# A change to a kernel

A Trainium2 kernel in raw Bass. Each change is traced through the code before it is run; then its result is given, and at the end why.

## The inputs

From the reference program:

~~~python
kernel_name = 'mk_gnn_resnorm_d1_gnn_r32_ce6c53'
~~~

The reference program's inputs, by name, type and shape:

~~~text
x: float32 [3125, 128]
src: int32 [53125]
dst: int32 [53125]
edge_attr_64: float32 [53125, 64]
L0_gnn_u: float32 [1, 4]
L0_gnn_W1: float32 [192, 128]
L0_gnn_b1: float32 [128]
L0_gnn_g1: float32 [128]
L0_gnn_be1: float32 [128]
L0_gnn_W2: float32 [256, 256]
L0_gnn_b2: float32 [256]
L0_gnn_g2: float32 [256]
L0_gnn_be2: float32 [256]
L0_gnn_Wl: float32 [256, 128]
L0_gnn_bl: float32 [128]
~~~

## The kernel

This version passes the check below. Parts that the changes do not touch are left out, as marked.

~~~python
from contextlib import ExitStack
import concourse.bass as bass
from concourse import mybir
F32 = mybir.dt.float32
BF16 = mybir.dt.bfloat16
I32 = mybir.dt.int32
ALU = mybir.AluOpType
ACT = mybir.ActivationFunctionType
AX_X = mybir.AxisListType.X
P = 128
EPS = 1e-5
TINY = 1e-20
TILES = 4
GROUP = TILES * P
U = 4
KEEP = 3
WIN = 64
# ... lines 18 to 36 stand in the diff
    assert NAGG >= N + WIN and NI % 2 == 0
    CH = 4 * PN
    CHUNKS = [(c, min(CH, N - c)) for c in range(0, N, CH)]
    NC = len(CHUNKS)
    DVE_MEAN = 2
    DVE_RELU = 4
    BATCH = [(t, min(4, NT - t)) for t in range(0, NT, 4)]
# ... lines 44 to 50 stand in the diff
    ctx = ExitStack()
    with ctx:
        def sb(name, shape, dt=F32):
            return ctx.enter_context(nc.sbuf_tensor(name, shape, dt))
        def pb(name, shape):
            return ctx.enter_context(nc.psum_tensor(name, shape, F32))
        def sem(name):
            return ctx.enter_context(nc.semaphore(name))
        GF = TILES * F
        res = sb("res", [P, NI * KEEP * GF])
        work = sb("work", [P, 6, GF])
        away = work[:, 0, :]
        sq = work[:, 4:6, :]
# ... lines 64 to 71 stand in the diff
        agg = sb("agg", [P, NAGG])
        cnt = sb("cnt", [P, NAGG])
        srci = sb("srci", [P, TILES, NG], I32)
        loc = sb("loc", [P, TILES, NG])
        basei = sb("basei", [1, NG], I32)
        ident = sb("ident", [P, P])
        w1x = sb("w1x", [P, F])
        w1e = sb("w1e", [P, 2, F])
        iota = sb("iota", [P, WIN])
        ones = sb("ones", [P, 1])
        onesb = sb("onesb", [P, P], BF16)
        epsc = sb("epsc", [P, 1])
        col = sb("col", [P, 24])
        cntc = sb("cntc", [P, NT])
        rowc = sb("rowc", [1, 4])
        rowi = sb("rowi", [1, 4], I32)
# ... lines 88 to 94 stand in the diff
        wsum = srci[:, :, :].rearrange("p j g -> p (j g)").bitcast(F32)[:, 0:U * WIN].rearrange(
            "p (q w) -> p q w", q=U)
        giota = hotb[:, :, :].rearrange("p q w -> p (q w)").bitcast(F32)
        at = NI * KEEP * GF
        def tail(n):
            nonlocal at
# ... lines 101 to 111 stand in the diff
        sgn = tail(F)
        gbc = tail(F)
        near = 0
# ... lines 115 to 118 left out
        h2 = head(H2 * N)
        xn = head(NT * F)
        w2 = head(H2 * P)
        wl = head(H2 * F)
        blr = head(F)
        zo = head(NT * F)
        h2r = head(H2 * N)
        z = head(NT * F)
# ... lines 127 to 129 left out
        bs3 = head(NT * 6)
        mv3 = head(NT * 2)
        rs3 = head(NT)
        nm3 = head(NT)
# ... lines 134 to 145 stand in the diff
        psS = pb("psS", [P, 512])
        psX = pb("psX", [P, 512])
        psA = [psH[0], psH[1], psC[0], psC[1]]
        negu = psX[:, 0:F].unsqueeze(1).broadcast_to([P, TILES, F])
        BANK = [psT[0], psT[1], psS] + psA
# ... lines 151 to 158 stand in the diff
        s_wsgn = sem("w1_signed")
        s_dv = sem("dve_chain")
# ... lines 161 to 180 stand in the diff
        h_ready = sem("h_ready")
        sq_ready = sem("sq_ready")
        h_summed = sem("h_summed")
# ... lines 184 to 187 left out
        cnt_ps = sem("cnt_psum_ready")
# ... lines 189 to 240 left out
        C_SUM, C_G, C_BE, C_B1, C_M, C_Q, C_V, C_SD, C_R, C_S, C_T, C_U, C_AG, C_NU = range(14)
        k2 = col[:, 14:20]
        def c(i, n=1):
            return col[:, i:i + n]
# ... lines 245 to 252 left out
        def first(i, q, back_by):
            return isinstance(i, int) and U * i + q < back_by
        def normalise(act, b, zv, zov):
            t0, n = BATCH[b]
# ... lines 257 to 260 left out
        def counts_out(q):
            q.dma_start(cntc[0:PN, :], cnt[0:1, 0:N]).then_inc(s_cc, 16)
        def counts_to_dram(q):
            q.wait_ge(s_rc, 2)
            q.dma_start(rc_dram.rearrange("(p t) -> p t", t=NT), cntc[0:PN, :]).then_inc(s_rcd, 16)
# ... lines 266 to 271 left out
        def invert_counts(dve):
# ... lines 273 to 275 left out
            dve.reciprocal(cntc[0:PN, :], cntc[0:PN, :]).then_inc(s_rc, 1)
        def general(dve, resg):
# ... lines 278 to 282 left out
            dve.wait_ge(hot_saved, 16 * NI)
# ... lines 284 to 286 left out
            dve.tensor_tensor(loc[:, :, :], loc[:, :, :],
                              psT[0][:, 0:NG].unsqueeze(1).broadcast_to([P, TILES, NG]), ALU.add).then_inc(g_iota, 1)
            with dve.Fori(0, NI) as i:
                for q in range(U):
# ... lines 291 to 297 left out
                    with dve.Fori(0, NB) as b:
                        dve.wait_ge(g_iota, (NB + 1) * g + b + 2)
                        for j in range(TILES):
                            last = dve.tensor_scalar(ghot[:, j * WIDE:(j + 1) * WIDE], now,
                                                     loc[:, j, bass.ds(g, 1)], None, ALU.is_equal)
                        last.then_inc(g_hot, 1)
                        dve.wait_ge(g_hot, NB * g + b + 1)
                        dve.tensor_scalar(now, now, float(WIDE), None, ALU.add).then_inc(g_iota, 1)
                        dve.wait_ge(g_summed, NB * g + b + 1)
                        a = agg[:, bass.ds(b * WIDE, WIDE)]
                        n = cnt[:, bass.ds(b * WIDE, WIDE)]
                        dve.tensor_tensor(a, a, psH[0][:, 0:WIDE], ALU.add)
                        dve.tensor_tensor(n, n, psH[1][:, 0:WIDE], ALU.add).then_inc(g_added, 1)
                        dve.wait_ge(g_added, NB * g + b + 1)
            none = res[:, NI * KEEP * GF - NAGG:NI * KEEP * GF]
# ... lines 313 to 315 left out
            dve.tensor_scalar(none, none, c(C_U), -1.0, ALU.mult, ALU.mult).then_inc(g_added, 1)
            dve.wait_ge(g_added, NB * NG + 2)
            dve.tensor_tensor(agg[:, :], agg[:, :], none, ALU.add)
            invert_counts(dve)
            dve.drain().then_inc(sums_over, 1)
# ... lines 321 to 332 stand in the diff
            sp.dma_start(w2x, W2[0:F, :]).then_inc(s_cols, 16)
            for k, v in ((C_G, g1), (C_BE, be1), (C_B1, b1)):
                sp.dma_start(c(k), v.rearrange("(p a) -> p a", a=1)).then_inc(s_cols, 16)
# ... lines 336 to 348 stand in the diff
            done = 0
            for part in YSAVES:
                t, n = part[0][0], sum(w for _, w in part)
                done += len(part)
# ... lines 353 to 384 stand in the diff
            wide = sp.value_load(rowi[0:1, 0:1], min_val=0, max_val=N)
            def load_hot(i, par):
                sp.dma_start((hotb, hotb2)[par][:, :, :].rearrange("p q w -> p (q w)"),
                             hot_dram[bass.ds(i, 1), :, :].rearrange("a p w -> (a p) w")
                             ).then_inc(hot_back[par], 16)
            def load_back(i):
# ... lines 391 to 394 left out
                sp.dma_start(resg(i, 0), spill[bass.ds(i + 1, 1), :, :].rearrange("a p f -> (a p) f")
                             ).then_inc(reload, 16)
            h2v = h2.rearrange("p (h t c) -> p h t c", h=H2, t=NT)
            xnv2 = xn[0:PN, :].rearrange("p (t f) -> p t f", t=NT)
# ... lines 399 to 405 stand in the diff
                        sp.dma_start(xnv2[a:b, bass.ds(k * XTP, XTP), :],
                                     x[bass.ds(k * XTP * PN, XTP * PN), :].rearrange("(t p) f -> p t f", p=PN)[a:b]
                                     ).then_inc(s_nodein, 16)
# ... lines 409 to 415 stand in the diff
                                 x[RCN * XTP * PN:N, :].rearrange("(t p) f -> p t f", p=PN)[a:b]).then_inc(s_nodein, 16)
            def load_weights():
                sp.dma_start(w2, W2[F:2 * F, :]).then_inc(s_nodein, 16)
                sp.dma_start(wl.rearrange("p (k c) -> p k c", k=H2), Wl.rearrange("(k p) c -> p k c", k=H2)
                             ).then_inc(s_nodein, 16)
                sp.dma_start(blr[0:PN, :], bl.partition_broadcast(PN)).then_inc(s_nodein, 16)
            with sp.If(wide < WIN):
# ... lines 423 to 446 left out
            with sp.Else():
# ... lines 448 to 458 left out
                with sp.Fori(0, RCN) as k:
# ... lines 460 to 464 left out
            zov = zo[0:PN, :].rearrange("p (t f) -> p t f", t=NT)
            for b, (t, n) in enumerate(BATCH):
                sp.wait_ge(s_zo, t + n)
                for c0, c1 in CUTS:
                    sp.dma_start(ov[c0:c1, t:t + n, :], zov[c0:c1, t:t + n, :]).then_inc(s_out, 16)
# ... lines 470 to 477 stand in the diff
                               pattern=[[-1, P]], channel_multiplier=1).then_inc(s_ident, 1)
            pool.memset(zeros, 0.0).then_inc(s_zr, 1)
            pool.iota(iota[:, :], [[1, WIN]], base=0, channel_multiplier=0,
                      allow_small_or_imprecise_dtypes=True)
            pool.memset(onesb[:, :], 1.0)
            pool.memset(ones[:, :], 1.0)
            pool.memset(epsc[:, :], EPS)
            pool.drain().then_inc(s_set, 1)
            def gather_x(q):
                rows = slot(0, q)
# ... lines 488 to 494 stand in the diff
                if i >= 2:
                    pool.wait_ge(h_ready, g - U + 1)
                if q == KEEP and i:
# ... lines 498 to 512 stand in the diff
            pool.wait_ge(s_idx, 1)
            for i in range(NI):
                for q in range(EARLY if i == 0 else 0, U):
                    gather(i, q)
            def add_window(i, q):
                g = U * i + q
                base = nc.values_load(basei[0:1, bass.ds(g, 1)], engines=(mybir.EngineType.Pool,), min_val=0,
                                      max_val=N, skip_runtime_bounds_check_because="dst holds node numbers")
                pool.wait_ge(wsum_ready, g + 1)
                if not first(i, q, 1):
                    pool.wait_ge(agg_added, g)
                w = agg[:, bass.ds(base, WIN)]
                pool.tensor_tensor(w, w, wsum[:, q, :], ALU.add).then_inc(agg_added, 1)
            wide = pool.value_load(rowi[0:1, 0:1], min_val=0, max_val=N)
            pool.wait_ge(agg_set, 2)
            pool.wait_ge(u_negated, 1)
            pool.tensor_scalar(agg[:, :], agg[:, :], c(C_NU), None, ALU.mult).then_inc(agg_set, 1)
            pool.wait_ge(agg_set, 3)
            with pool.If(wide < WIN):
# ... lines 532 to 534 left out
                with pool.Fori(1, NI // 2) as k:
# ... lines 536 to 542 left out
            for c0, cw in CHUNKS[DVE_MEAN:]:
                pool.tensor_tensor(agg[:, c0:c0 + cw], agg[:, c0:c0 + cw], cnt[:, c0:c0 + cw], ALU.mult
                                   ).then_inc(s_meanp, 1)
# ... lines 546 to 580 stand in the diff
                    last = pe.matmul(psH[b % 2][0:PN, t * F:(t + 1) * F], xtv[:, t0 + t, :], w1x[:, :],
                                     start=True, stop=True)
                last.then_inc(s_yps, 1)
            pe.wait_ge(s_idx, 1)
            pe.wait_ge(s_set, 1)
# ... lines 586 to 612 stand in the diff
                        pe.wait_ge(xg_copied, q - 1)
                    for j in range(TILES):
                        last = pe.transpose(psC[q % 2][:, j * P:(j + 1) * P], slot(0, q)[:, j * F:(j + 1) * F],
# ... lines 616 to 626 stand in the diff
                    for j in range(TILES):
                        last = pe.matmul(psH[q % 2][:, j * F:(j + 1) * F], xgt[q % 2][:, j * P:(j + 1) * P], w1x[:, :],
# ... lines 629 to 646 stand in the diff
                counts(i)
            turn_first(0)
            for q in range(U):
                if q < U - 1:
# ... lines 651 to 659 stand in the diff
            last.then_inc(s_folded, 1)
            pe.wait_ge(s_uin, 1)
            pe.matmul(psX[:, 0:F], work[:, 3, F:2 * F], work[:, 3, 0:F], start=True, stop=True).then_inc(s_ups, 1)
            wide = pe.value_load(rowi[0:1, 0:1], min_val=0, max_val=N)
            def window_sum(i, q):
# ... lines 665 to 667 left out
                if not first(i, q, 4):
                    pe.wait_ge(wsum_ready, g - 3)
                for j in range(TILES):
                    n = min(WIN + BEYOND, (TILES - j) * WIN)
                    last = pe.matmul(psA[q][:, 0:n], mx[:, q, j * F:(j + 1) * F], hotf[:, q, j * WIN:j * WIN + n],
                                     start=(j == 0), stop=(j == TILES - 1))
                last.then_inc(summed, 1)
# ... lines 675 to 681 left out
            with pe.Else():
# ... lines 683 to 685 left out
                with pe.Fori(0, NG) as g:
                    with pe.Fori(0, NB) as b:
# ... lines 688 to 692 left out
                        for j in range(TILES):
                            last = pe.matmul(psH[1][:, 0:WIDE], work[:, 3, F:2 * F],
                                             ghot[:, j * WIDE:(j + 1) * WIDE], start=(j == 0), stop=(j == TILES - 1))
                        last.then_inc(g_summed, 1)
            pe.wait_ge(s_w2s, 1)
            for h in range(H2):
                last = pe.matmul(psX[:, 2 * F + h:2 * F + h + 1], w2[:, h * P:(h + 1) * P], c(C_U), start=True,
                                 stop=True)
            last.then_inc(s_w2s, 1)
# ... lines 702 to 720 left out
            assert len(BATCH) <= len(BANK)
            for b, (t0, n) in enumerate(BATCH):
                pe.wait_ge(s_h2r, b + 1 if b < DVE_RELU else H2 * (b + 1) - DVE_RELU)
                pe.wait_ge(s_h2rd, min(b + 1, DVE_RELU))
                for t in range(n):
                    o = BANK[b][0:PN, t * F:(t + 1) * F]
                    for h in range(H2):
                        n0 = h * N + (t0 + t) * PN
                        last = pe.matmul(o, h2r[:, n0:n0 + PN], wl[:, h * F:(h + 1) * F], start=False,
                                         stop=(t == n - 1 and h == H2 - 1))
                last.then_inc(s_ops, 1)
                if 1 <= b < len(BATCH) - 3:
# ... lines 733 to 757 stand in the diff
                    act.wait_ge(prod_ready, q - 1)
                act.activation(xgt[q % 2], psC[q % 2][:, :], ACT.Copy).then_inc(xg_copied, 1)
            def squares(i, q):
                g = U * i + q
                act.wait_ge(h_ready, g + 1)
                if q == KEEP:
                    act.dma_start(spill[bass.ds(i, 1), :, :].rearrange("a p f -> (a p) f"), away).then_inc(spilled, 16)
                elif q == KEEP - 1:
                    act.wait_ge(hotb_ready, U * i + U)
                    act.dma_start(hot_dram[bass.ds(i, 1), :, :].rearrange("a p w -> (a p) w"),
                                  hotb[:, :, :].rearrange("p q w -> p (q w)")).then_inc(hot_saved, 16)
# ... lines 769 to 804 stand in the diff
            act.wait_ge(s_bn1, 4)
            act.activation(c(C_SD), c(C_V), ACT.Sqrt).then_inc(s_sqrt1, 1)
            mark_edgeless(1)
            wide = act.value_load(rowi[0:1, 0:1], min_val=0, max_val=N)
            def hot_rows(i, q, par, uses):
# ... lines 810 to 812 left out
                if not first(i, q, 4):
                    act.wait_ge(summed, g - 3)
                act.activation(hotf[:, q, :], (hotb, hotb2)[par][:, q, :], ACT.Copy).then_inc(hotf_ready, 1)
            def window_out(i, q):
                g = U * i + q
                act.wait_ge(summed, g + 1)
                if not first(i, q, 4):
                    act.wait_ge(agg_added, g - 3)
                act.activation(wsum[:, q, :], psA[q][:, 0:WIN], ACT.Copy).then_inc(wsum_ready, 1)
# ... lines 822 to 828 left out
            act.wait_ge(prod_ready, NG)
# ... lines 830 to 837 left out
            for n, (c0, cw) in enumerate(CHUNKS):
                act.wait_ge(s_h2, H2 * (n + 1))
# ... lines 840 to 859 left out
            for b, (t0, n) in enumerate(BATCH):
                act.wait_ge(s_rag, b + 1)
                act.activation(rs3[0:PN, t0:t0 + n], m3[:, t0:t0 + n, 1], ACT.Sqrt, bias=epsc[0:PN, :]
# ... lines 863 to 865 left out
            normalise(act, len(BATCH) - 1, zv, zov)
        @block.vector
        def _(dve):
            chain = [0]
            def link(ins):
                chain[0] += 1
                ins.then_inc(s_dv, 1)
                dve.wait_ge(s_dv, chain[0])
            dve.memset(w1e[:, :, :], 0.0).then_inc(s_w, 1)
            dve.memset(cnt[:, :], 0.0)
            dve.wait_ge(s_w1x, 32)
# ... lines 877 to 909 stand in the diff
            dve.memset(col[:, C_M:C_M + 1], 0.0).then_inc(s_idx, 1)
            def onehot_b(i, q):
                g = U * i + q
                if q == 0 and not (isinstance(i, int) and i == 0):
                    dve.wait_ge(cnt_ps, i)
                    dve.wait_ge(hot_saved, 16 * i)
                dve.tensor_tensor(hotb[:, q, :].rearrange("p (j w) -> p j w", j=TILES),
                                  iota[:, :].unsqueeze(1).broadcast_to([P, TILES, WIN]),
                                  loc[:, :, bass.ds(g, 1)].broadcast_to([P, TILES, WIN]), ALU.is_equal).then_inc(hotb_ready, 1)
# ... lines 919 to 926 stand in the diff
                        dve.wait_ge(cnt_added, g)
                    w = cnt[:, bass.ds(bases[q], WIN)]
                    dve.tensor_tensor(w, w, psC[0][:, q * WIN:(q + 1) * WIN], ALU.add).then_inc(cnt_added, 1)
            def make_h(i, q):
                g = U * i + q
                dve.wait_ge(prod_ready, g + 1)
                if isinstance(i, int) and i == 0 and q < EARLY:
                    dve.tensor_copy(slot(i, q), psH[q % 2][:, :]).then_inc(h_ready, 1)
                    return
                dve.wait_ge(gathered[q], 64 * i if q < EARLY else 64 * (i + 1))
                dve.tensor_tensor(slot(i, q), psH[q % 2][:, :], slot(i, q), ALU.add).then_inc(h_ready, 1)
            def sum_h(i, q):
                g = U * i + q
                dve.wait_ge(h_ready, g + 1)
                if not first(i, q, 1):
                    dve.wait_ge(h_summed, g)
                dve.tensor_tensor(psS[:, :], slot(i, q), psS[:, :], ALU.add).then_inc(h_summed, 1)
            def sum_sq(i, q):
# ... lines 945 to 948 left out
                dve.tensor_tensor(psX[:, :], sq[:, q % 2, :], psX[:, :], ALU.add).then_inc(sq_summed, 1)
# ... lines 950 to 952 left out
            def edge_step(i):
                for q in range(U):
                    if isinstance(i, int) and U * i + q == NG - 1:
                        add_counts(i)
                    make_h(i, q)
                    if q < U - 1:
                        onehot_b(i, q + 1)
                    elif not (isinstance(i, int) and i == NI - 1):
                        onehot_b(i + 1, 0)
                    sum_h(i, q)
                    if q == 1 and not (isinstance(i, int) and i == 0):
                        add_counts(i - 1)
                    if isinstance(i, int) and U * i + q == NG - 1:
                        dve.wait_ge(h_summed, NG)
                        dve.wait_ge(sq_summed, NG - 1)
                        fold(0, psS)
# ... lines 969 to 984 stand in the diff
            edge_step(NI - 1)
            dve.wait_ge(sq_summed, NG)
            fold(1, psX)
# ... lines 988 to 993 left out
            bn(dve.tensor_scalar(c(C_M, 2), psT[0][:, 0:2], 1.0 / E, None, ALU.mult))
            bn(dve.tensor_tensor(c(C_V), c(C_M), c(C_M), ALU.mult))
            bn(dve.tensor_tensor(c(C_V), c(C_Q), c(C_V), ALU.subtract))
            bn(dve.tensor_scalar(c(C_V), c(C_V), 0.0, EPS, ALU.max, ALU.add))
            bn(dve.tensor_tensor(c(C_M), c(C_M), c(C_B1), ALU.add))
            bn(dve.tensor_tensor(c(C_M), c(C_B1), c(C_M), ALU.subtract))
# ... lines 1000 to 1002 left out
            dve.wait_ge(spilled, 16 * NI)
            dve.tensor_scalar(work[:, 3, 0:F], ident[:, :], c(C_U), -1.0, ALU.mult, ALU.mult)
            dve.memset(work[:, 3, F:2 * F], 1.0).then_inc(s_uin, 1)
            dve.tensor_scalar(c(C_NU), c(C_U), -1.0, None, ALU.mult).then_inc(u_negated, 1)
# ... lines 1007 to 1032 left out
            dve.tensor_scalar(w2, w2, c(C_S), None, ALU.mult).then_inc(s_w2s, 1)
# ... lines 1034 to 1039 left out
            for n, (c0, cw) in enumerate(CHUNKS):
                for h in range(H2):
# ... lines 1042 to 1044 left out
                    dve.tensor_tensor(hc, BANK[k % len(BANK)][:, 0:cw], hc, ALU.add).then_inc(s_h2, 1)
                dve.wait_ge(s_h2, H2 * n + 1)
# ... lines 1047 to 1068 left out
            for h in range(H2):
                last = dve.scalar_tensor_tensor(out=colh[:, 12 + h:13 + h], in0=colh[:, 14 + h:15 + h],
# ... lines 1071 to 1073 left out
            dve.wait_ge(s_h2, NC * H2)
            for k in range(DVE_RELU + 1):
                for part, n in ((0, k), (1, k - 1)):
# ... lines 1077 to 1083 left out
                    else:
                        dve.wait_ge(s_h2n, n + 1)
                        dve.tensor_scalar(h2r[:, N + c0:N + c0 + cw], hc, 0.0, None, ALU.max).then_inc(s_h2rd, 1)
# ... lines 1087 to 1089 left out
            def out_relu(b):
                t0, n = BATCH[b]
                dve.wait_ge(s_ops, b + 1)
                dve.scalar_tensor_tensor(out=z[0:PN, t0 * F:(t0 + n) * F], in0=BANK[b][0:PN, 0:n * F], scalar=0.0,
                                         in1=xn[0:PN, t0 * F:(t0 + n) * F], op0=ALU.max, op1=ALU.add).then_inc(s_z, 1)
            def row_stats(b):
                t0, n = BATCH[b]
# ... lines 1097 to 1100 left out
            def join_stats(b):
                t0, n = BATCH[b]
# ... lines 1103 to 1106 left out
            def rstd(b):
                t0, n = BATCH[b]
                dve.wait_ge(s_sqrt3, b + 1)
                dve.reciprocal(rs3[0:PN, t0:t0 + n], rs3[0:PN, t0:t0 + n]).then_inc(s_rs, 1)
            def shift(b):
                t0, n = BATCH[b]
                dve.wait_ge(s_rs, b + 1)
                dve.scalar_tensor_tensor(out=nm3[0:PN, t0:t0 + n], in0=m3[:, t0:t0 + n, 0], scalar=-1.0,
                                         in1=rs3[0:PN, t0:t0 + n], op0=ALU.mult, op1=ALU.mult).then_inc(s_ln, 1)
            NBT = len(BATCH)
# ... lines 1117 to 1123 left out
_INS = ['x', 'src', 'dst', 'edge_attr_64', 'L0_gnn_W1', 'L0_gnn_b1', 'L0_gnn_g1', 'L0_gnn_be1', 'L0_gnn_W2',
        'L0_gnn_b2', 'L0_gnn_g2', 'L0_gnn_be2', 'L0_gnn_Wl', 'L0_gnn_bl']
def kernel(**inputs):
    import numpy as np
    import concourse.bacc as bacc
# ... lines 1129 to 1140 stand in the diff
~~~

## The check

Each version is built for the chip and then run in the instruction-level simulator with its race detector on. The run must end, and the outputs must be finite and agree with the reference within bounds. A version can fail by a data race, a semaphore race, a deadlock, NaN or inf, wrong values, a read of memory that it has not written, or a refusal by the build. The simulator fills memory that was never written with NaN and refuses most reads of bytes that still belong to an earlier tile.

## Change 1, to the kernel above

~~~diff
--- before.py
+++ after.py
@@ -18,19 +18,15 @@
 BEYOND = 64
 WIDE = 256
 EARLY = 3
-def gnn_kernel(nc, x, src, dst, ea, W1, b1, g1, be1, W2, b2, g2, be2, Wl, bl, out):
+def gnn_kernel(nc, E, x, xt, src, dst, dst_rows, ea, W1, b1, g1, be1, W2, b2, g2, be2, Wl, bl, out):
     N, F = x.shape
-    E, FE = ea.shape
+    NG, FE = ea.shape[0], ea.shape[1] // 2
     H2 = W2.shape[1] // P
     NT = 25
     PN = N // NT
-    NG = (E + GROUP - 1) // GROUP
     NI = NG // U
     assert F == P and FE * 2 == P and NT * PN == N and NG == NI * U and H2 == 2
-    LAST = E - (NG - 1) * GROUP
-    LP = LAST // TILES
-    LR = LAST - LP * TILES
-    PAD = N
+    assert (NG - 1) * GROUP < E <= NG * GROUP
     YROWS = 25 * P
     NB = (N + WIDE) // WIDE
     NAGG = NB * WIDE
@@ -44,7 +40,7 @@
     XLOADS = [BATCH[0:1], BATCH[1:2], BATCH[2:4], BATCH[4:]]
     YSAVES = [BATCH[0:2], BATCH[2:4], BATCH[4:6], BATCH[6:]]
     ytab = nc.dram_tensor("ytab", (YROWS, F), F32, kind="Internal").ap()
-    h2x_dram = nc.dram_tensor("h2x_dram", (NT, P, H2 * PN), F32, kind="Internal").ap()
+    h2x_dram = nc.dram_tensor("h2x_dram", (P, H2, N), F32, kind="Internal").ap()
     spill = nc.dram_tensor("spill", (NI, P, TILES * F), F32, kind="Internal").ap()
     rc_dram = nc.dram_tensor("rc_dram", (N,), F32, kind="Internal").ap()
     hot_dram = nc.dram_tensor("hot_dram", (NI, P, U * TILES * WIN), BF16, kind="Internal").ap()
@@ -64,8 +60,7 @@
         mx = work[:, 0:4, :]
         back = work[:, 4, :]
         work2 = sb("work2", [P, 4, TILES * WIN])
-        ear = work2[:, 0:2, :]
-        eat = work2[:, 2:4, :]
+        eat = work2
         hotf = work2
         hotb = sb("hotb", [P, U, TILES * WIN], BF16)
         hotb2 = work[:, 5, :].bitcast(BF16).rearrange("p (q w) -> p q w", q=U)
@@ -88,7 +83,6 @@
         RCN = NI // 2 - 5
         XTP = NT // RCN
         CUTS = [(0, PN // 16 * 16), (PN // 16 * 16, PN)]
-        ROWS = [(0, (NG - 1) // 16 * 16), ((NG - 1) // 16 * 16, NG - 1)]
         NODEIN = 16 * ((H2 + len(CUTS)) * (RCN + 1) + 3 + 3 * H2)
         TAB = 16 * (len(CUTS) * len(YSAVES) + 1)
         ghot = work2[:, :, :].rearrange("p q w -> p (q w)")
@@ -101,11 +95,10 @@
             at -= n
             return res[:, at:at + n]
         xt0 = tail(N)
-        xn0 = tail(NT * F)
         ysb = tail(NT * F)
-        srow = tail(GROUP)
+        dsti = tail(TILES * NG)
         drow = tail(GROUP)
-        srowf = tail(GROUP)
+        drowb = tail(P)
         drowf = tail(GROUP)
         rowst = tail(4)
         zeros = tail(F)
@@ -134,12 +127,14 @@
         colh = head(16)
         mv2 = head(2 * H2)
         assert H2 * N + NT * F + (H2 + H2 + 1) * P <= 9 * KEEP * GF and near <= (NI - 3) * KEEP * GF
+        XP = 20
+        XW = XP * NT
+        XN = PN // XP
+        XLAST = (PN - XN * XP) * NT
         w2x = agg[:, 0:H2 * P]
-        h2x = agg[:, H2 * P:H2 * P + H2 * PN]
-        assert H2 * P + H2 * PN <= GF
+        h2x = agg[:, 3 * GF:3 * GF + H2 * XW]
         xgt = [agg[:, (1 + k) * GF:(2 + k) * GF] for k in range(2)]
-        srci0 = agg[:, 3 * GF:3 * GF + EARLY * TILES].bitcast(I32).rearrange("p (g j) -> p g j", g=EARLY)
-        assert NT == NI - 1 and all((i + 1) * KEEP * GF <= NI * KEEP * GF - N + i * PN for i in range(NT))
+        assert XW <= 512 and XLAST and XN + 1 <= (NI * KEEP * GF - N) // (KEEP * GF) - 1
         psT = [pb(f"psT{i}", [P, 512]) for i in range(2)]
         psH = [pb(f"psH{i}", [P, GF]) for i in range(2)]
         psC = [pb(f"psC{i}", [P, GF]) for i in range(2)]
@@ -151,8 +146,8 @@
         s_x = [sem(f"x_loaded{k}") for k in range(len(XLOADS))]
         s_w1x = sem("w1x_loaded")
         s_w = sem("w_loaded")
-        s_rowset = sem("rows_preset")
-        s_rows = sem("rows_loaded")
+        s_rows = sem("dst_loaded")
+        s_src = sem("src_loaded")
         s_cols = sem("cols_loaded")
         s_ident = sem("ident_ready")
         s_pool = sem("pool_chain")
@@ -161,20 +156,16 @@
         s_rowf = sem("rows_as_float")
         s_rowt = sem("rows_turned")
         s_idx = sem("indices_ready")
-        s_xps = sem("x_turned_psum")
-        s_xt = sem("xt_ready")
         s_yps = sem("y_psum")
         s_ysb = sem("y_ready")
         s_zr = sem("zeros_ready")
         s_tab = sem("table_written")
+        x_ps = sem("w2_x_psum")
         x_out = sem("w2_x_copied")
         x_saved = sem("w2_x_saved")
-        ea_loaded = [sem(f"ea_loaded{i}") for i in range(2)]
-        ea_turned = sem("ea_turned")
-        eat_ready = sem("eat_ready")
+        ea_loaded = [sem(f"ea_loaded{i}") for i in range(U)]
         prod_ready = sem("ea_product_ready")
         gathered = [sem(f"gathered{i}") for i in range(U)]
-        s_src0 = sem("first_sources_loaded")
         x_gathered = [sem(f"x_rows_gathered{i}") for i in range(EARLY)]
         xg_turned = sem("x_rows_turned")
         xg_copied = sem("x_rows_copied")
@@ -321,12 +312,10 @@
         block = ctx.enter_context(nc.Block())
         @block.sync
         def _(sp):
-            xv = x.rearrange("(p t) f -> p t f", t=NT)
-            xnv = xn0[0:PN, :].rearrange("p (t f) -> p t f", t=NT)
             for k, part in enumerate(XLOADS):
                 t, n = part[0][0], sum(w for _, w in part)
-                for a, b in CUTS:
-                    sp.dma_start(xnv[a:b, t:t + n, :], xv[a:b, t:t + n, :]).then_inc(s_x[k], 16)
+                sp.dma_start(xt0[:, t * PN:(t + n) * PN].rearrange("f (t p) -> f t p", t=n), xt[:, t:t + n, :]
+                             ).then_inc(s_x[k], 16)
             sp.wait_ge(s_w, 1)
             sp.dma_start(w1e[0:FE, 0, :], W1[F:F + FE, :]).then_inc(s_cols, 16)
             sp.dma_start(w1e[FE:P, 1, :], W1[F:F + FE, :]).then_inc(s_cols, 16)
@@ -336,13 +325,11 @@
             sp.wait_ge(s_zr, 1)
             sp.dma_start(ytab[N:YROWS, :], zeros[0:YROWS - N, :]).then_inc(s_tab, 16)
             def load_ea(i, q):
-                if not first(i, q, 2):
-                    sp.wait_ge(ea_turned, U * i + q - 1)
-                s = ea_loaded[q % 2]
-                sp.dma_start(ear[:, q % 2, :],
-                             ea[bass.ds((i * U + q) * GROUP, GROUP), :].rearrange(
-                                 "(p j) f -> p (j f)", j=TILES)).then_inc(s, 16)
-            for q in range(2):
+                if not first(i, q, U):
+                    sp.wait_ge(prod_ready, U * i + q - U + 1)
+                sp.dma_start(eat[:, q, :], ea[bass.ds(i * U + q, 1), :, :].rearrange("g p e -> (g p) e")
+                             ).then_inc(ea_loaded[q], 16)
+            for q in range(U):
                 load_ea(0, q)
             yv = ytab[0:N, :].rearrange("(p t) f -> p t f", t=NT)
             ysv = ysb[0:PN, :].rearrange("p (t f) -> p t f", t=NT)
@@ -353,32 +340,13 @@
                 sp.wait_ge(s_ysb, done)
                 for a, b in CUTS:
                     sp.dma_start(yv[a:b, t:t + n, :], ysv[a:b, t:t + n, :]).then_inc(s_tab, 16)
-            for q in range(2, U):
-                load_ea(0, q)
             for k, v in enumerate((g2, be2, b2)):
                 for h in range(H2):
                     sp.dma_start(k2[:, 2 * k + h:2 * k + h + 1],
                                  v[h * P:(h + 1) * P].rearrange("(p a) -> p a", a=1)).then_inc(s_nodein, 16)
-            with sp.Fori(1, NI - 1) as i:
+            with sp.Fori(1, NI) as i:
                 for q in range(U):
                     load_ea(i, q)
-            for q in range(U - 1):
-                load_ea(NI - 1, q)
-            sp.wait_ge(ea_turned, NG - 2)
-            sp.wait_ge(s_tab, TAB)
-            e0 = (NG - 1) * GROUP
-            s = ea_loaded[1]
-            sp.dma_start(ear[0:LP, 1, :],
-                         ea[e0:e0 + LP * TILES, :].rearrange("(p j) f -> p (j f)", j=TILES)).then_inc(s, 16)
-            sp.dma_start(ear[LP:LP + 1, 1, 0:LR * FE],
-                         ea[e0 + LP * TILES:E, :].rearrange("(p j) f -> p (j f)", p=1)).then_inc(s, 16)
-            zr = ytab[N:YROWS, :].rearrange("r f -> (r f)")
-            n1 = (TILES - LR) * FE
-            sp.dma_start(ear[LP:LP + 1, 1, LR * FE:],
-                         zr[0:n1].rearrange("(p f) -> p f", p=1)).then_inc(s, 16)
-            n2 = (P - LP - 1) * TILES * FE
-            sp.dma_start(ear[LP + 1:P, 1, :],
-                         zr[n1:n1 + n2].rearrange("(p f) -> p f", f=TILES * FE)).then_inc(s, 16)
             sp.wait_ge(spilled, 16 * NI)
             sp.wait_ge(hot_saved, 16 * NI)
             sp.wait_ge(s_folded, 3)
@@ -399,7 +367,7 @@
             def load_nodes(k, half):
                 for h in range(H2 if half == 0 else 0):
                     sp.dma_start(h2v[:, h, bass.ds(k * XTP, XTP), :],
-                                 h2x_dram[bass.ds(k * XTP, XTP), :, h * PN:(h + 1) * PN].rearrange("t p c -> p t c")
+                                 h2x_dram[:, h, bass.ds(k * XTP * PN, XTP * PN)].rearrange("p (t c) -> p t c", c=PN)
                                  ).then_inc(s_nodein, 16)
                 if half == 1:
                     for a, b in CUTS:
@@ -409,7 +377,7 @@
             def load_rest():
                 for h in range(H2):
                     sp.dma_start(h2v[:, h, RCN * XTP:NT, :],
-                                 h2x_dram[RCN * XTP:NT, :, h * PN:(h + 1) * PN].rearrange("t p c -> p t c")
+                                 h2x_dram[:, h, RCN * XTP * PN:N].rearrange("p (t c) -> p t c", c=PN)
                                  ).then_inc(s_nodein, 16)
                 for a, b in CUTS:
                     sp.dma_start(xnv2[a:b, RCN * XTP:NT, :],
@@ -470,8 +438,6 @@
             sp.wait_ge(s_out, 16 * len(CUTS) * len(BATCH))
         @block.gpsimd
         def _(pool):
-            pool.memset(srow.bitcast(I32), PAD)
-            pool.memset(drow.bitcast(I32), PAD).then_inc(s_rowset, 1)
             pool.memset(ident[:, :], 0.0).then_inc(s_pool, 1)
             pool.wait_ge(s_pool, 1)
             pool.affine_select(out=ident[:, :], in_=ident[:, :], compare_op=ALU.not_equal, fill=1.0, base=0,
@@ -488,7 +454,7 @@
                 for j in range(TILES):
                     pool.indirect_dma_start(
                         rows[:, j * F:(j + 1) * F], None, x,
-                        bass.IndirectOffsetOnAxis(ap=srci0[:, q, j:j + 1], axis=0)
+                        bass.IndirectOffsetOnAxis(ap=srci[:, j, q:q + 1], axis=0)
                     ).then_inc(x_gathered[q], 16)
             def gather(i, q):
                 g = U * i + q
@@ -498,15 +464,15 @@
                     pool.wait_ge(spilled, 16 * i)
                     pool.wait_ge(sq_ready, g - U + 1)
                     pool.wait_ge(h_summed, g - U + 1)
-                if i == NI - 1 and q == 0:
-                    pool.wait_ge(cnt_ps, NT)
+                if (i + 1) * KEEP * GF > NI * KEEP * GF - N and q == 0:
+                    pool.wait_ge(x_ps, XN + 1)
                 rows = res[:, (i * KEEP + q) * GF:(i * KEEP + q + 1) * GF] if q < KEEP else away
                 for j in range(TILES):
                     pool.indirect_dma_start(
                         rows[:, j * F:(j + 1) * F], None, ytab,
                         bass.IndirectOffsetOnAxis(ap=srci[:, j, g:g + 1], axis=0)
                     ).then_inc(gathered[q], 16)
-            pool.wait_ge(s_src0, 16)
+            pool.wait_ge(s_src, 16)
             for q in range(EARLY):
                 gather_x(q)
             pool.wait_ge(s_tab, TAB)
@@ -546,35 +512,18 @@
         @block.tensor
         def _(pe):
             pe.wait_ge(s_ident, 1)
-            def turn_lists():
+            def spread_bases():
                 pe.wait_ge(s_rowf, 2)
-                for k, r in enumerate((srowf, drowf)):
-                    rv = r[0:NG, :].rearrange("g (p j) -> g j p", j=TILES)
-                    for j in range(TILES):
-                        last = pe.transpose((psS, psX)[k][:, j * NG:(j + 1) * NG], rv[:, j, :], ident[0:NG, 0:NG])
-                    last.then_inc(s_rowt, 1)
-                pe.transpose(psT[0][0:1, 0:NG], rowst[0:NG, 0:1], ident[0:NG, 0:NG])
+                pe.matmul(psT[0][:, 0:NG], drowb[0:NG, :], ident[0:NG, 0:NG], start=True, stop=True)
                 pe.transpose(psT[1][0:1, 0:NG], rowst[0:NG, 2:3], ident[0:NG, 0:NG]).then_inc(s_rowt, 1)
-            xv = xn0[0:PN, :].rearrange("p (t f) -> p t f", t=NT)
-            xtv = xt0.rearrange("f (p t) -> f t p", t=NT)
-            def turn_x(b):
-                t0, n = BATCH[b]
-                pe.wait_ge(s_x[next(k for k, part in enumerate(XLOADS) if BATCH[b] in part)], 16 * len(CUTS))
-                if b >= 2:
-                    pe.wait_ge(s_xt, b - 1)
-                for t in range(n):
-                    last = pe.transpose(psC[b % 2][:, t * PN:(t + 1) * PN], xv[:, t0 + t, :], ident[0:PN, 0:PN])
-                last.then_inc(s_xps, 1)
+            xtv = xt0.rearrange("f (t p) -> f t p", t=NT)
             LISTS = len(BATCH) - 1
-            turn_x(0)
             for b, (t0, n) in enumerate(BATCH):
-                if b + 1 < len(BATCH):
-                    turn_x(b + 1)
-                pe.wait_ge(s_xt, b + 1)
+                pe.wait_ge(s_x[next(k for k, part in enumerate(XLOADS) if BATCH[b] in part)], 16)
                 if b == 0:
                     pe.wait_ge(s_wsgn, 1)
                 if b == LISTS:
-                    turn_lists()
+                    spread_bases()
                 if b >= 2:
                     pe.wait_ge(s_ysb, b - 1)
                 for t in range(n):
@@ -586,27 +535,14 @@
             pe.wait_ge(s_wsgn, 2)
             def product(i, q):
                 g = U * i + q
-                pe.wait_ge(ea_loaded[q % 2], 16 * (2 * i + q // 2 + 1) if not (isinstance(i, int) and g == NG - 1)
-                           else 16 * (2 * i + q // 2 + 4))
-                if not first(i, q, 2):
-                    pe.wait_ge(eat_ready, g - 1)
-                for b in range(2):
-                    last = pe.transpose(psT[q % 2][:, b * P:(b + 1) * P], ear[:, q % 2, b * P:(b + 1) * P], ident[:, :])
-                last.then_inc(ea_turned, 1)
-                pe.wait_ge(eat_ready, g + 1)
+                pe.wait_ge(ea_loaded[q], 16 * (i + 1))
                 if not first(i, q, 2):
                     pe.wait_ge(h_ready, g - 1)
                 for b in range(2):
-                    last = pe.matmul(psH[q % 2][:, b * 2 * F:(b + 1) * 2 * F], eat[:, q % 2, b * P:(b + 1) * P],
+                    last = pe.matmul(psH[q % 2][:, b * 2 * F:(b + 1) * 2 * F], eat[:, q, b * P:(b + 1) * P],
                                      w1e[:, :, :].rearrange("p a f -> p (a f)"), start=True, stop=True)
                 last.then_inc(prod_ready, 1)
             def turn_first(q):
-                pe.wait_ge(ea_loaded[q % 2], 16 * (q // 2 + 1))
-                if q >= 2:
-                    pe.wait_ge(eat_ready, q - 1)
-                for b in range(2):
-                    last = pe.transpose(psT[q % 2][:, b * P:(b + 1) * P], ear[:, q % 2, b * P:(b + 1) * P], ident[:, :])
-                last.then_inc(ea_turned, 1)
                 if q < EARLY:
                     pe.wait_ge(x_gathered[q], 64)
                     if q >= 2:
@@ -616,11 +552,11 @@
                                             ident[:, :])
                     last.then_inc(xg_turned, 1)
             def product_first(q):
-                pe.wait_ge(eat_ready, q + 1)
+                pe.wait_ge(ea_loaded[q], 16)
                 if q >= 2:
                     pe.wait_ge(h_ready, q - 1)
                 for b in range(2):
-                    last = pe.matmul(psH[q % 2][:, b * 2 * F:(b + 1) * 2 * F], eat[:, q % 2, b * P:(b + 1) * P],
+                    last = pe.matmul(psH[q % 2][:, b * 2 * F:(b + 1) * 2 * F], eat[:, q, b * P:(b + 1) * P],
                                      w1e[:, :, :].rearrange("p a f -> p (a f)"), start=(b == 0), stop=(q >= EARLY and b == 1))
                 if q < EARLY:
                     pe.wait_ge(xg_copied, q + 1)
@@ -629,18 +565,20 @@
                                          start=False, stop=(j == TILES - 1))
                 last.then_inc(prod_ready, 1)
             def counts(i):
-                turned_out = not (isinstance(i, int) and i == NI - 1)
                 pe.wait_ge(hotb_ready, U * (i + 1))
                 if not (isinstance(i, int) and i == 0):
                     pe.wait_ge(cnt_added, U * i)
-                for q in range(U):
-                    for j in range(TILES):
-                        last = pe.matmul(psC[0][:, q * WIN:(q + 1) * WIN], onesb[:, :], hotb[:, q, j * WIN:(j + 1) * WIN],
-                                  start=(j == 0), stop=(j == TILES - 1))
-                for h in range(H2 if turned_out else 0):
-                    last = pe.matmul(psC[0][:, U * WIN + h * PN:U * WIN + (h + 1) * PN], w2x[:, h * P:(h + 1) * P],
-                              xt0[:, bass.ds(i * PN, PN)], start=True, stop=True)
+                for j in range(TILES):
+                    last = pe.matmul(psC[0][:, 0:U * WIN].rearrange("p (q w) -> p q w", q=U), onesb[:, :],
+                                     hotb[:, :, j * WIN:(j + 1) * WIN], start=(j == 0), stop=(j == TILES - 1))
                 last.then_inc(cnt_ps, 1)
+            def x_product(k, n):
+                if not (isinstance(k, int) and k == 0):
+                    pe.wait_ge(x_out, H2 * k)
+                for h in range(H2):
+                    last = pe.matmul(psT[h][:, 0:n * NT].rearrange("o (p t) -> o p t", t=NT), w2x[:, h * P:(h + 1) * P],
+                                     xtv[:, :, bass.ds(k * XP, n)].rearrange("f t p -> f p t"), start=True, stop=True)
+                last.then_inc(x_ps, 1)
             def edge_step(i):
                 for q in range(U):
                     product(i, q)
@@ -651,9 +589,12 @@
                     turn_first(q + 1)
                 product_first(q)
             counts(0)
-            with pe.Fori(1, NI - 1) as i:
+            with pe.Fori(1, XN + 1) as i:
+                x_product(i - 1, XP)
                 edge_step(i)
-            edge_step(NI - 1)
+            x_product(XN, PN - XN * XP)
+            with pe.Fori(XN + 1, NI) as i:
+                edge_step(i)
             for k in range(2):
                 pe.wait_ge(s_folded, k + 1)
                 last = pe.matmul(psT[0][:, k:k + 1], sq_fold(k), ones[:, :], start=True, stop=True)
@@ -733,25 +674,14 @@
                     bias(b + 3)
         @block.scalar
         def _(act):
-            act.dma_start(srci0, src[0:EARLY * GROUP].rearrange("(g p j) -> p g j", p=P, j=TILES)).then_inc(s_src0, 16)
             act.dma_start(w1x[:, :], W1[0:F, :]).then_inc(s_w1x, 16)
             act.dma_start(gbc, g1.partition_broadcast(P)).then_inc(s_w1x, 16)
-            act.wait_ge(s_rowset, 1)
-            for r, d in ((srow, src), (drow, dst)):
-                for a, b in ROWS:
-                    act.dma_start(r[a:b, :].bitcast(I32),
-                                  d[a * GROUP:b * GROUP].rearrange("(g e) -> g e", e=GROUP)).then_inc(s_rows, 16)
-                act.dma_start(r[NG - 1:NG, 0:LAST].bitcast(I32),
-                              d[(NG - 1) * GROUP:E].rearrange("(g e) -> g e", g=1)).then_inc(s_rows, 16)
+            act.dma_start(srci[:, :, :], src).then_inc(s_src, 16)
+            act.dma_start(drow[0:NG, :].bitcast(I32), dst_rows).then_inc(s_rows, 16)
+            act.dma_start(dsti.bitcast(I32).rearrange("p (j g) -> p j g", j=TILES), dst).then_inc(s_rows, 16)
             for b, (t, n) in enumerate(BATCH):
                 act.wait_ge(s_yps, b + 1)
                 act.activation(ysb[0:PN, t * F:(t + n) * F], psH[b % 2][0:PN, 0:n * F], ACT.Copy).then_inc(s_ysb, 1)
-            def turned(i, q):
-                g = U * i + q
-                act.wait_ge(ea_turned, g + 1)
-                if not first(i, q, 2):
-                    act.wait_ge(prod_ready, g - 1)
-                act.activation(eat[:, q % 2, :], psT[q % 2][:, 0:2 * P], ACT.Copy).then_inc(eat_ready, 1)
             def x_rows_out(q):
                 act.wait_ge(xg_turned, q + 1)
                 if q >= 2:
@@ -769,36 +699,33 @@
                 if not first(i, q, 2):
                     act.wait_ge(sq_summed, g - 1)
                 act.activation(sq[:, q % 2, :], slot(i, q), ACT.Square).then_inc(sq_ready, 1)
-            def x_product_out(i):
-                act.wait_ge(cnt_ps, i + 1)
-                if not (isinstance(i, int) and i == 0):
-                    act.wait_ge(x_saved, 16 * i)
-                act.activation(h2x, psC[0][:, U * WIN:U * WIN + H2 * PN], ACT.Copy).then_inc(x_out, 1)
-                act.wait_ge(x_out, i + 1)
-                act.dma_start(h2x_dram[bass.ds(i, 1), :, :].rearrange("a p c -> (a p) c"), h2x).then_inc(x_saved, 16)
+            def x_product_out(k, n):
+                act.wait_ge(x_ps, k + 1)
+                if not (isinstance(k, int) and k == 0):
+                    act.wait_ge(x_saved, 16 * k)
+                for h in range(H2):
+                    act.activation(h2x[:, h * XW:h * XW + n * NT], psT[h][:, 0:n * NT], ACT.Copy).then_inc(x_out, 1)
+                act.wait_ge(x_out, H2 * (k + 1))
+                act.dma_start(h2x_dram[:, :, bass.ds(k * XW, n * NT)],
+                              h2x.rearrange("p (h c) -> p h c", h=H2)[:, :, 0:n * NT]).then_inc(x_saved, 16)
             def edge_step(i):
                 for q in range(U):
-                    if q < U - 1:
-                        turned(i, q + 1)
-                        if isinstance(i, int) and i == 0 and q + 1 < EARLY:
-                            x_rows_out(q + 1)
-                    elif not (isinstance(i, int) and i == NI - 1):
-                        turned(i + 1, 0)
-                    if q == 0 and not (isinstance(i, int) and i == 0):
-                        x_product_out(i - 1)
+                    if isinstance(i, int) and i == 0 and q + 1 < EARLY:
+                        x_rows_out(q + 1)
                     squares(i, q)
-            act.wait_ge(s_idx, 1)
-            turned(0, 0)
             x_rows_out(0)
             edge_step(0)
             act.wait_ge(s_tab, TAB)
-            with act.Fori(1, NI - 1) as i:
+            with act.Fori(1, XN + 1) as i:
+                x_product_out(i - 1, XP)
                 edge_step(i)
-            edge_step(NI - 1)
+            x_product_out(XN, PN - XN * XP)
+            with act.Fori(XN + 1, NI) as i:
+                edge_step(i)
             def mark_edgeless(half):
                 if half == 0:
                     act.wait_ge(cnt_added, NG)
-                    act.wait_ge(x_saved, 16 * NT)
+                    act.wait_ge(x_saved, 16 * (XN + 1))
                 cut = slice(half * NAGG // 2, (half + 1) * NAGG // 2)
                 act.activation(agg[:, cut], cnt[:, cut], ACT.Relu, bias=ones[:, :], scale=-1.0).then_inc(agg_set, 1)
             mark_edgeless(0)
@@ -877,33 +804,29 @@
             link(dve.tensor_scalar(sgn, gbc, 0.0, 2.0, ALU.is_ge, ALU.mult))
             link(dve.tensor_scalar(sgn, sgn, -1.0, None, ALU.add))
             dve.tensor_tensor(w1x[:, :], w1x[:, :], sgn, ALU.mult).then_inc(s_wsgn, 1)
-            xtv = xt0.rearrange("f (p t) -> f t p", t=NT)
-            def turned_x(b):
-                t0, n = BATCH[b]
-                dve.wait_ge(s_xps, b + 1)
-                dve.tensor_copy(xtv[:, t0:t0 + n, :], psC[b % 2][:, 0:n * PN].rearrange("f (t p) -> f t p", t=n)
-                                ).then_inc(s_xt, 1)
-            turned_x(0)
-            turned_x(1)
-            dve.wait_ge(s_rows, 96)
-            dve.tensor_copy(srowf[0:NG, :], srow[0:NG, :].bitcast(I32))
+            dve.wait_ge(s_rows, 32)
             link(dve.tensor_copy(drowf[0:NG, :], drow[0:NG, :].bitcast(I32)))
-            turned_x(2)
+            dve.tensor_copy(loc[:, :, :].rearrange("p j g -> p (j g)"), dsti.bitcast(I32))
             dve.tensor_reduce(rowst[0:NG, 0:1], drowf[0:NG, :], AX_X, ALU.min)
-            turned_x(3)
             link(dve.tensor_reduce(rowst[0:NG, 1:2], drowf[0:NG, :], AX_X, ALU.max))
-            turned_x(4)
-            dve.tensor_scalar(drowf[0:NG, :], drowf[0:NG, :], rowst[0:NG, 0:1], None, ALU.subtract).then_inc(s_rowf, 1)
+            dve.tensor_copy(drowb[0:NG, :], rowst[0:NG, 0:1].broadcast_to([NG, P])).then_inc(s_rowf, 1)
             dve.tensor_tensor(rowst[0:NG, 2:3], rowst[0:NG, 1:2], rowst[0:NG, 0:1], ALU.subtract).then_inc(s_rowf, 1)
-            for b in range(5, len(BATCH)):
-                turned_x(b)
-            dve.wait_ge(s_rowt, 3)
-            link(dve.tensor_copy(srci[:, :, :].rearrange("p j g -> p (j g)"), psS[:, 0:TILES * NG]))
             dve.wait_ge(s_cols, 16 * 6)
             for a in range(2):
                 last = dve.tensor_tensor(w1e[:, a, :], w1e[:, a, :], sgn, ALU.mult)
             last.then_inc(s_wsgn, 1)
-            dve.tensor_copy(loc[:, :, :].rearrange("p j g -> p (j g)"), psX[:, 0:TILES * NG])
+            link(dve.tensor_scalar(c(C_AG), c(C_G), 0.0, 2.0, ALU.is_ge, ALU.mult))
+            link(dve.tensor_scalar(c(C_AG), c(C_AG), -1.0, None, ALU.add))
+            link(dve.tensor_tensor(c(C_B1), c(C_B1), c(C_AG), ALU.mult))
+            link(dve.tensor_tensor(c(C_AG), c(C_G), c(C_AG), ALU.mult))
+            link(dve.tensor_scalar(c(C_AG), c(C_AG), TINY, None, ALU.max))
+            link(dve.reciprocal(c(C_T), c(C_AG)))
+            link(dve.tensor_tensor(c(C_T), c(C_T), c(C_BE), ALU.mult))
+            dve.memset(psS[:, :], 0.0)
+            dve.memset(psX[:, :], 0.0)
+            dve.wait_ge(s_rowt, 1)
+            link(dve.tensor_tensor(loc[:, :, :], loc[:, :, :], psT[0][:, 0:NG].unsqueeze(1).broadcast_to([P, TILES, NG]),
+                                   ALU.subtract))
             link(dve.tensor_reduce(rowc[0:1, 0:1], psT[1][0:1, 0:NG], AX_X, ALU.max))
             dve.tensor_copy(rowi[0:1, 0:1], rowc[0:1, 0:1])
             link(dve.tensor_copy(basei[0:1, :], psT[0][0:1, 0:NG]))
@@ -919,8 +842,6 @@
             def add_counts(i):
                 bases = [dve.value_load(basei[0:1, bass.ds(U * i + q, 1)], min_val=0, max_val=N) for q in range(U)]
                 dve.wait_ge(cnt_ps, i + 1)
-                if not (isinstance(i, int) and i == NI - 1):
-                    dve.wait_ge(x_out, i + 1)
                 for q in range(U):
                     g = U * i + q
                     if not first(i, q, 1):
@@ -969,16 +890,7 @@
                     sum_sq(i, q)
             dve.wait_ge(s_set, 1)
             dve.wait_ge(s_idx, 1)
-            link(dve.tensor_scalar(c(C_AG), c(C_G), 0.0, 2.0, ALU.is_ge, ALU.mult))
-            link(dve.tensor_scalar(c(C_AG), c(C_AG), -1.0, None, ALU.add))
-            link(dve.tensor_tensor(c(C_B1), c(C_B1), c(C_AG), ALU.mult))
-            link(dve.tensor_tensor(c(C_AG), c(C_G), c(C_AG), ALU.mult))
-            link(dve.tensor_scalar(c(C_AG), c(C_AG), TINY, None, ALU.max))
-            link(dve.reciprocal(c(C_T), c(C_AG)))
-            link(dve.tensor_tensor(c(C_T), c(C_T), c(C_BE), ALU.mult))
             onehot_b(0, 0)
-            dve.memset(psS[:, :], 0.0)
-            dve.memset(psX[:, :], 0.0)
             edge_step(0)
             with dve.Fori(1, NI - 1) as i:
                 edge_step(i)
@@ -1129,12 +1041,30 @@
     from concourse.bass_utils import run_bass_kernel_spmd as run
     nc = bacc.Bacc("TRN2", target_bir_lowering=False, num_devices=1)
     arrays, args = {}, []
-    for name in _INS:
-        a = np.ascontiguousarray(inputs[name])
+    given = {name: np.asarray(inputs[name]) for name in _INS}
+    x, src, dst, ea = (given[name] for name in _INS[:4])
+    N, F = x.shape
+    E, FE = ea.shape
+    NT = 25
+    NG = -(-E // GROUP)
+    def whole_groups(a, fill):
+        return np.concatenate([a, np.full((NG * GROUP - E,) + a.shape[1:], fill, a.dtype)])
+    src, dst, ea = whole_groups(src, N), whole_groups(dst, N), whole_groups(ea, 0)
+    laid = {
+        'x': x,
+        'x_turned': x.reshape(N // NT, NT, F).transpose(2, 1, 0),
+        'src': src.reshape(NG, P, TILES).transpose(1, 2, 0),
+        'dst': dst.reshape(NG, P, TILES).transpose(1, 2, 0),
+        'dst_rows': dst.reshape(NG, GROUP),
+        'edge_attr': ea.reshape(NG, P, 2, 2, FE).transpose(0, 3, 4, 2, 1).reshape(NG, 2 * FE, 2 * P),
+    }
+    laid.update((name, given[name]) for name in _INS[4:])
+    for name, a in laid.items():
+        a = np.ascontiguousarray(a)
         arrays[f"in_{name}"] = a
         args.append(nc.dram_tensor(f"in_{name}", a.shape, mybir.dt.from_np(a.dtype), kind="ExternalInput").ap())
     shape = inputs['x'].shape
     args.append(nc.dram_tensor("out_dram", shape, F32, kind="ExternalOutput").ap())
-    gnn_kernel(nc, *args)
+    gnn_kernel(nc, E, *args)
     r = run(nc, [arrays], core_ids=[0])
     return r.results[0]["out_dram"]
~~~

### Trace

1. The diff, hunk by hunk.
- Constants and signature: `NG`, `FE` come from the pre-laid `ea`; the tail constants go.
- `h2x_dram` becomes (P, H2, N).
- `ear` goes; `eat` is all of `work2`, four slots.
- Tail: `xn0`, `srow`, `srowf` go; `dsti`, `drowb` come.
- `h2x` moves to `agg[:, 3*GF:]`; `XP`, `XW`, `XN`, `XLAST` are new.
- Semaphores: `x_ps`, `s_src`, four `ea_loaded`; `ea_turned`, `eat_ready`, `s_xt`, `s_xps`, `s_rowset` go.
- SP: x arrives turned, `load_ea` is paced by `prod_ready`, the ragged last load goes.
- Pool: indices come from `srci`; late gathers wait for `x_ps`.
- PE: `spread_bases` and `x_product` on psT; transposes of x and ea go; counts become four matmuls.
- ACT: `turned` goes; `x_product_out` reads psT.
- DVE: list conversion, the C_AG chain and the psS/psX memsets move.
- Host: arrays are padded and laid out.

2. Sizes. The old assert `NT == NI - 1` held, so NI = 26 and NG = 104. `zeros[0:YROWS - N]` has at most 128 rows and row N must exist in ytab, so PN is 123 to 127. Then XN = 6, XW = 500, and XLAST is 75 to 175, nonzero. The last assert asks 7 <= 22. All new asserts hold.

3. Is the x layout right? `x.reshape(N // NT, NT, F).transpose(2, 1, 0)` puts node p*25+t at [f, t, p], and `xt0` has it at column t*PN+p. `x_product` reads `xtv[:, :, bass.ds(k * XP, n)]` in order p, t, so output column p*25+t of trip k is node k*500+p*25+t. `h2x_dram[:, :, bass.ds(k * XW, n * NT)]` is in node order, and `load_nodes` takes contiguous nodes. It agrees. 500 fp32 columns fit one 2 KiB bank.

4. Is the ea layout right? The host transpose gives row b*64+f and column a*128+p for edge j = 2a+b. The old PE transpose of 128 columns gave the same. Padding rows are 0, src and dst N, as the old `PAD`. Values agree.

5. `eat` slots. Group 4 (i=1, q=0) loads after `prod_ready` >= 1, which is product 0 done. Group 103 waits for 100, which is product 99. `ea_loaded[q]` has one DMA in flight, and `16 * (i + 1)` matches. `hotf` shares the bytes, but `act.wait_ge(prod_ready, NG)` comes before its writes.

6. psT through the x products. Trip k=0 follows DVE's reads of the bases, since PE has seen `h_ready` 2 by then and the links precede it. Trip k waits `x_out` 2k; the last, k=6, waits 12. ACT waits `x_ps` k+1 and `x_saved` 16k before refilling `h2x`. The fold matmul into psT[0] comes after `s_folded`, which lies behind ACT's later `sq_ready`. Columns 1536 to 2535 of agg lie clear of `xgt` and `w2x`. This part holds.

7. Late gathers over xt0: for N near 3125, i = 23, 24, 25 pass 39936 - N, and i=23 waits `x_ps` 7, reached early in the loop. The tail below (ysb, dsti, drowb, rowst) is covered by `s_tab` TAB and `s_idx`.

8. Bases. `drowb[0:NG, :]` against a 104-row identity gives out[m, g] = min of g on all 128 partitions. DVE subtracts it with one PSUM operand. `s_rowt` is now raised once, on the second TensorE instruction, and awaited at 1. `s_rows` receives 32. `loc` is copied before several linked operations, so its read is ordered.

9. The removed `eat_ready` wait. What else did it carry? In the y loop, BATCH has seven entries; b=6 writes psH[0] and ACT reads it with `act.activation(ysb[0:PN, ...], psH[b % 2]...)` after `s_yps` 7. PE waits `s_ysb, b - 1` only at b >= 2, so its last wait is `s_ysb` >= 5, which covers batch 4. Batches 5 and 6 are left unawaited.
After the loop come `s_idx` 1, `s_set` 1 and `s_wsgn` 2. Formerly `product_first(0)` began with `eat_ready` 1, raised by ACT's `turned(0, 0)`, which stands after all y copies in ACT's queue. That closed the hazard.

10. Does a remaining wait close it? PE order now: `turn_first(0)` waits `x_gathered[0]` and writes psC[0]; `turn_first(1)` waits `x_gathered[1]`; `product_first(0)` waits `ea_loaded[0]` 16 and then writes psH[0] with two matmuls. The wait `xg_copied, q + 1`, which would imply ACT's progress, comes only after those two.
- `ea_loaded[0]`: SP issues load 0 before its `s_ysb` waits.
- `x_gathered`: Pool waits only `s_src` 16 there; the wait on TAB comes after `gather_x`.
- `s_idx` and `s_wsgn`: DVE waits `s_w1x`, `s_rows`, `s_cols`, `s_rowt`. The first two are DMAs that ACT issued before its y copies, and `s_rowt` comes from `spread_bases`, before the matmul of b=6.
- `s_set`: Pool's setup alone.
No path leads from ACT's batch 6 read to PE's write of psH[0]. For psH[1], `product_first(1)` follows `xg_copied` 1, behind all y copies; only psH[0] is open.

11. Would timing order it? That does not supply an order: the engines run independently, and the Trainium skill, on PSUM, says a TensorE write beside a ScalarE read of one bank and quadrant is a collision unless a semaphore keeps them apart. Usually the DVE links give ACT time, so values might still come out right, but a detector judges by order.

12. Remaining: the counts matmul over `[P, U, WIN]` is one group per bank, with `cnt_added` before reuse. psS and psX memsets have no PE writer left at that time. No wait cycle appears, and no operand looks illegal. Some SP waits before the h2x reload are left out; nothing rests on them.

13. Forecast: the first fault expected is the unordered pair on psH[0], the y copy of batch 6 on ACT against the first edge product on PE. It is present in the wait structure on every schedule, and no other fault competes with it.

Verdict before the run: it fails with a data race (chance of passing: 8 in 100).

### Result

The version failed with a data race.

~~~text
PsumBankConflict: PSUM bank conflict (core 0): PE WRITE(psH0) and the earlier Activation READ(psH0) both use PSUM bank 2, partitions 0-31, and nothing orders them: the earlier instruction is Activation instruction #12 and engine PE is only synchronized with Activation instructions through #10.
Prior Instruction I-2642 : ACT Activation wait:S[y_psum]>=7 out=[dt.float32@res_set+36683:[[39936, 125], [1, 128]]] in=[dt.float32@psH0_set:[[512, 125], [1, 128]], 0, 1, 0] func=ActivationFunctionType.Copy  update:S[y_ready]++1
Current Instruction I-2221 :  PE Matmult wait:S[ea_loaded0]>=16 out=[dt.float32@psH0_set:[[512, 128], [1, 256]]] in=[dt.float32@w1e_set:[[256, 128], [1, 256]], dt.float32@work2_set:[[1024, 128], [1, 128]]] start_tensor_calc=True stop_tensor_calc=False tile_size=(128, 128) tile_position=(0, 0) 
~~~

## Trying a fix

Steps 9 and 10 found this. ACT's wait `y_psum` >= 7 marks the batch 6 copy, Activation #12; PE's writer is `product_first(0)`. PE knows ACT only through #10, batch 4, its last `s_ysb` wait. A wait for all seven copies, placed after the y loop, supplies the order.

~~~diff
--- before.py
+++ after.py
@@ -531,4 +531,5 @@
                                      start=True, stop=True)
                 last.then_inc(s_yps, 1)
+            pe.wait_ge(s_ysb, len(BATCH))
             pe.wait_ge(s_idx, 1)
             pe.wait_ge(s_set, 1)
~~~

ACT raises `s_ysb` once per batch, seven in all, so the wait puts the reads of batches 5 and 6 before any edge write to psH[0] or psH[1]. No cycle arises: all seven `s_yps` increments precede the wait, and the copies need nothing later from PE. The removed transposes stay out. The remaining risk is a fault hidden behind this one, perhaps in a left-out wait on `x_saved`; the printed counts for psT, `eat` and `h2x` agree. Chance of passing: 87 in 100.

The patched version passed the check.

The patched version passed, which confirms that the order missing on psH[0] is now supplied by a real wait, with no deadlock and no second fault under the check; it was not run on a chip. The patch cures the fault. It gives up the overlap of `turn_first(0)` and `turn_first(1)` with the last y copies, though those transposes write psC and not psH. A wait just before the first matmul of `product_first(0)` would also do.

## Why change 1 failed

The deciding rule, on the PSUM page of the Trainium skill and in the message, is that accesses by two engines to one bank and quadrant must be ordered. Before the change, `pe.wait_ge(eat_ready, q + 1)` gave that order, because ACT's `turned(0, 0)` stood after every y copy in its queue. That page says an overlap raises `PSUM_COLLISION` and that the colliding read mostly gets wrong data; unordered, PE could also overwrite the batch before it is copied. A chip run is exposed when PE's write overlaps ACT's read or comes before it (not run).

The trace in hindsight. Steps 9 and 10 decided it, and they hold: the search for another path from ACT's last y copies to PE's first edge product came up empty, and they rightly left only psH[0] open. The patched version adds one wait, and with it the x layout, the ea slots, the psT reuse and the late gathers of steps 3 to 8 pass the check as one whole; no run tested those hunks alone. Step 12 left some SP waits unseen, and its "nothing rests on them" is too strong. The pass shows no fault there.

To carry over. When a stage and its semaphore are removed, list which earlier instructions on the signalling engine's queue that wait also covered, and check that every later access of another engine that conflicts with theirs is still ordered after them; in PSUM that is any access to the same bank and quadrant.
